# A change to a kernel

A Trainium2 kernel in raw Bass. Each change is traced through the code before it is run; then its result is given, and at the end why.

## The inputs

From the reference program:

~~~python
kernel_name = 'mk_audio_tower_d1_tok_audfeat1024_r4_abd26c'
~~~

The reference program's inputs, by name, type and shape:

~~~text
x: float32 [16, 2048, 64]
L0_tok_W: float32 [1024, 256]
L0_tok_b: float32 [256]
L0_tok_gamma: float32 [1024]
L0_tok_beta: float32 [1024]
L0_attn_W_q: float32 [512, 256]
L0_attn_W_k: float32 [512, 256]
L0_attn_W_v: float32 [256, 256]
L0_attn_W_alpha_w: float32 [512, 256]
L0_attn_W_alpha_b: float32 [512]
L0_attn_W_o: float32 [256, 256]
L0_ffn_w_red: float32 [256, 16]
L0_ffn_wg: float32 [8, 16]
L0_ffn_W1: float32 [8, 256, 512]
L0_ffn_b1: float32 [8, 512]
L0_ffn_W2: float32 [8, 512, 256]
L0_ffn_b2: float32 [8, 256]
~~~

## The kernel

This version passes the check below. Parts that the changes do not touch are left out, as marked.

~~~python
from contextlib import ExitStack
import numpy as np
import concourse.bass as bass
from concourse import mybir
F32 = mybir.dt.float32
F16 = mybir.dt.float16
I32 = mybir.dt.int32
U32 = mybir.dt.uint32
ALU = mybir.AluOpType
ACT = mybir.ActivationFunctionType
AX = mybir.AxisListType.X
P = 128
B, L, DIN = 16, 2048, 64
# ... lines 14 to 16 left out
NTOK = (L - PATCH) // STRIDE + 1
KG = GROUP // P
KC = 2 * KG
D = 256
DC = D // P
HEADS, DH = 8, 64
HD = HEADS * DH
E, FF = 8, 512
FC = FF // P
TILES = 2 * B
# ... lines 27 to 32 left out
MIXC = D + E
SLOTS = (B * NTOK + E * (P - 1)) // P
RING = 6
# ... lines 36 to 52 left out
        self.engine, self.sem, self.per = engine, sem, per
# ... lines 54 to 62 left out
def build(nc, x, tok_W, tok_b, tok_gamma, tok_beta, W_q, W_k, W_v, W_aw, W_ab, W_o,
          w_red, wg, W1, b1, W2, b2, out):
    with ExitStack() as ctx:
        def sb(name, shape, dt=F32):
            return ctx.enter_context(nc.sbuf_tensor(name, shape, dt))
        def sem(name):
            return ctx.enter_context(nc.semaphore(name))
# ... lines 70 to 73 left out
        banks = ctx.enter_context(nc.psum_tensor("banks", [P, 8, 512], F32))
        rows = sb("rows", [P, TILES, ROWT])
        vo = sb("vo", [P, TILES, MIXC])
        w1h = sb("w1h", [P, E * DC, FF], F16)
        w1l = sb("w1l", [P, E * DC, FF], F16)
# ... lines 79 to 83 left out
        ident = sb("ident", [P, P])
# ... lines 85 to 100 left out
        wtok_h = early[:, 0:1024].bitcast(F16).rearrange("p (k d) -> p k d", k=KC)
        wtok_l = early[:, 1024:2048].bitcast(F16).rearrange("p (k d) -> p k d", k=KC)
        gT_h = early[:, 2048:2562].bitcast(F16).rearrange("p (k g) -> p k g", k=KG)
        gT_l = early[:, 2562:3076].bitcast(F16).rearrange("p (k g) -> p k g", k=KG)
# ... lines 105 to 111 left out
        wqka_h = proj[:, 0:1536].bitcast(F16).rearrange("p (c o) -> p c o", c=DC)
        wqka_l = proj[:, 1536:3072].bitcast(F16).rearrange("p (c o) -> p c o", c=DC)
        wv_h = sb("wv_h", [P, DC, D], F16)
        wv_l = sb("wv_l", [P, DC, D], F16)
        wo_h = sb("wo_h", [P, DC, MIXC], F16)
        wo_l = sb("wo_l", [P, DC, MIXC], F16)
        xn = sb("xn", [P, 2, D])
        xnT_h = sb("xnT_h", [P, DC, 2 * P], F16)
        xnT_l = sb("xnT_l", [P, DC, 2 * P], F16)
        u = sb("u", [P, DC, 2 * P])
        vT_h = sb("vT_h", [P, DC, 2 * P], F16)
        vT_l = sb("vT_l", [P, DC, 2 * P], F16)
# ... lines 124 to 133 left out
        stage1 = sb("stage1", [P, 512])
# ... lines 135 to 142 left out
        for (lo, hi), home, slots_ in zip(GATE_ROWS, (early[:, 3076:4100], proj[:, 0:1024]),
# ... lines 144 to 146 left out
            gates.append(dict(n=n, a=home[0:n, 0:T], b=home[0:n, T:2 * T], m=home[0:n, 2 * T:3 * T + 1], slots=slots_[0:n],
                              b_turned=banks[0:n, 0, 0:T], a_turned=banks[0:n, 0, T:2 * T]))
# ... lines 149 to 159 left out
        def over(cols):
            nonlocal at
            at += cols
            assert at <= TILES * MIXC
            return flat[:, at - cols:at]
        lg = over(256).rearrange("p (t e) -> p t e", e=E)
        oh = over(128).bitcast(F16).rearrange("p (t e) -> p t e", e=E)
        t8 = over(256).rearrange("p (t e) -> p t e", e=E)
        cum = over(256).rearrange("p (t e) -> p t e", e=E)
        cmp8 = over(SLOTS * E).rearrange("p (i e) -> p i e", e=E)
        rt = over(32 * 4)
        mx, mw, sumexp, posf = (rt[:, 32 * i:32 * i + 32] for i in range(4))
        tiles8, magic8 = over(8), over(8)
        padded = over(10)[:, 0:E + 1]
        starts = over(10)[:, 0:E + 1]
        slotf = over(SLOTS)
        posd, magic = over(32), over(32)
        slot_of, place_of = (over(16).bitcast(F16) for _ in range(2))
        score = over(32)
        score_parts = over(32).bitcast(F16).rearrange("p (h t) -> p h t", h=2)
        in_slot = early[:, 4096:4096 + TILES * SLOTS // 2].bitcast(F16).rearrange("p (g i t) -> p g i t", g=B, t=2)
        carried = early[:, 1536:1536 + 3 * TILES * SLOTS // 2].bitcast(F16).rearrange("p (g v i t) -> p g v i t",
                                                                                     g=B, v=3, t=2)
        at_place = proj[:, 0:TILES * P // 2].bitcast(F16).rearrange("p (g j t) -> p g j t", g=B, t=2)
        found_ids = banks[:, 5, 0:SLOTS]
        found_scores = banks[:, 7, 0:2 * SLOTS].rearrange("p (v i) -> p v i", v=2)
        score_high, empty, slot_id = over(SLOTS), over(SLOTS), over(SLOTS)
        slot_score = over(SLOTS)
        gather_id = over(SLOTS).bitcast(I32)
        store_id = over(SLOTS).bitcast(I32)
# ... lines 190 to 205 stand in the diff
        ids16 = sb("ids16", [P, TILES], F16)
        rank_w = sb("rank_w", [P, E])
        rank_w16 = sb("rank_w16", [P, E], F16)
        slot_no = sb("slot_no", [P, SLOTS])
        slot_twice = sb("slot_twice", [P, SLOTS, 2], F16)
        ii = sb("ii", [P, 2 * P], I32)
        place_twice = sb("place_twice", [P, P, 2], F16)
        wred_sb = sb("wred_sb", [P, DC, 16])
# ... lines 214 to 221 left out
        router_T = wbd[0:16].rearrange("p k m -> p (k m)")[:, 0:D + E]
        names = """consts consts2 const_steps_p wload raw_in_0 raw_in_1 raw_in_2 raw_in_3 raw_in_4 misc_in tok_b_in gamma_in beta_in tok_w_in wsplit_hi wsplit_lo
            factors_done gamma_wide_ready beta_wide_ready bias_ready colsum_ready wfull_ready tokw_hi tokw_lo tokw_lo_v tok_bias_done
            router_in router_norm router_root router_steps router_prep router_t router_centre router_weights router_mm router_done out_mm out_hi out_lo
            x_in xt_ready xt_hi xt_evac gst_done gst_moved gst_steps patch_steps patch_ready patch_root tok_done h_done ln_steps var_ready rstd_ready xn_ready
            xnt_ready xhi_done xlo_done q_ready k_ready al_ready q_copied qk_done al_copied act_steps
            ln_done sp_steps sp_done vt_ready u_steps u_done vh_done vl_done vo_ready vo_copied
            w_in w_hi w_lo
# ... lines 230 to 237 stand in the diff
            return banks[:, i, 0:n]
        def apart(engine, value):
            if not isinstance(value, int):
                value = engine.snap(engine.to_reg(value))
            engine.wait_ge(s["consts"], 1)
            return value
        block = ctx.enter_context(nc.Block())
        @block.sync
        def _(sp_):
            def load_raw(m, w):
                rows_ = 4 if m < 3 else 2
                at = 4 * m if m < 3 else 12 + 2 * (m - 3)
                sp_.dma_start(raw[:, at:at + rows_, :], w.rearrange("(o p) c -> p o c", p=P)).then_inc(s[f"raw_in_{m}"], 16)
            def load_x(b):
                if not (isinstance(b, int) and b == 0):
                    sp_.wait_ge(s["xt_ready"], 2 * b)
                    sp_.wait_ge(s["gst_done"], b)
                sp_.dma_start(xg, x[b].rearrange("(j g r) c -> g j (r c)", j=2, r=STRIDE)).then_inc(s["x_in"], 16)
            def move_stats(b):
                sp_.wait_ge(s["gst_done"], b + 1)
                sp_.dma_start(gst_next[0:P - 1, :, :], gst[1:P, :, :]).then_inc(s["gst_moved"], 16)
                sp_.dma_start(gst_next[P - 1:P, 0, :], gst[0:1, 1, :]).then_inc(s["gst_moved"], 16)
            def load_expert_part(n):
                if not (isinstance(n, int) and n == 0):
                    sp_.wait_ge(s["w_lo"], 2 * n)
                sp_.dma_start(stage1[:], W1.rearrange("e (c p) f -> (e c) p f", p=P)[n]).then_inc(s["w_in"], 16)
                sp_.dma_start(stage2[:].rearrange("p (q d) -> p q d", q=2),
                              W2.rearrange("e (n q p) d -> (e n) p q d", q=2, p=P)[n]).then_inc(s["w_in"], 16)
            def load_factor(dst, factor):
                return sp_.dma_start(dst[:], factor.rearrange("(d t) -> d t", t=PATCH).unsqueeze(0)
                                     .to_broadcast([2, DIN, PATCH]))
            load_factor(gam_raw, tok_gamma).then_inc(s["gamma_in"], 16)
            sp_.dma_start(wraw[DIN:P], tok_W.rearrange("(d k t) o -> t d k o", k=KC, t=2)[1]).then_inc(s["tok_w_in"], 16)
            load_x(0)
            load_factor(bet_raw, tok_beta).then_inc(s["beta_in"], 16)
            sp_.dma_start(tok_b_wide[:], tok_b.partition_broadcast(P)).then_inc(s["tok_b_in"], 16)
# ... lines 274 to 278 left out
            sp_.dma_start(alpha_bias[:], W_ab.partition_broadcast(P)).then_inc(s["misc_in"], 16)
# ... lines 280 to 283 left out
            with sp_.Fori(3, B) as b:
# ... lines 285 to 289 left out
            def store_gates(n):
                lo, hi = GATE_ROWS[n]
                sp_.wait_ge(s["lam_slots_done"], n + 1)
                sp_.dma_start(lam_by_chunk.rearrange("c b h s -> (b h) c s")[lo:hi], gates[n]["slots"]).then_inc(s["lam_out"], 16)
                sp_.wait_ge(s["lam_done"], n + 1)
                sp_.dma_start(lam_by_head[lo:hi], gates[n]["a"]).then_inc(s["lam_out"], 16)
            store_gates(0)
            sp_.wait_ge(s["tok_done"], TILES)
            sp_.wait_ge(s["lam_out"], 32)
            def load_tile_decays(p, k, first=False):
                if not first:
                    sp_.wait_ge(s["lam_used"], 4 * p + k - 3)
                sp_.dma_start(lam_tile[:, k, :], lam_by_chunk[CT * (k % 2):CT * (k % 2) + CT, 2 * p + k // 2]
                              .rearrange("c h s -> c (h s)").unsqueeze(1).to_broadcast([CT, CH, HEADS * SPAN])
                              ).then_inc(s[f"lam_in_{k}"], 16)
            def load_head_decays(p, half, first=False):
                if not first:
                    sp_.wait_ge(s["q_done"], 2 * p + half - 1)
                sp_.dma_start(lam_head[:, half, :],
# ... lines 309 to 320 left out
            assert FIRST == 2 * 6
            for p in range(1, 4):
                load_decays(p)
            store_gates(1)
            for p in range(4, 6):
                load_decays(p)
            sp_.wait_ge(s["lam_out"], 64)
            for p in range(6, PAIRS):
# ... lines 329 to 341 stand in the diff
            pe.wait_ge(s["consts"], 1)
            def keep_busy(n):
                for _ in range(n):
                    mm(bank(6), w1h[:, 0, 0:P], w1h[:, 0, :], start=True, stop=True)
            def keep_warm(n):
                for _ in range(n):
                    mm(bank(6, P), ident[:], ident[:], start=True, stop=True)
            def column_sums():
                pe.wait_ge(s["gamma_wide_ready"], 1)
                pe.wait_ge(s["tok_w_in"], 32)
                for k in range(KC):
                    last = mm(bank(4, D), gamma_wide[:, k, :], wraw[:, k, :], start=(k == 0), stop=(k == KC - 1))
                last.then_inc(s["colsum_ready"], 1)
            def beta_row():
                pe.wait_ge(s["beta_wide_ready"], 1)
                for k in range(KC):
                    last = mm(bank(1, D), beta_wide[:, k, :], wraw[:, k, :], start=(k == 0), stop=(k == KC - 1))
                last.then_inc(s["bias_ready"], 1)
            def turn_weights(n):
                if n >= 3:
                    pe.wait_ge(s["wsplit_lo"], n - 2)
                if n < 6:
                    m, c = n // 2, n % 2
                    pe.wait_ge(s[f"raw_in_{m}"], 16)
                    for o in range(4):
                        last = tr(bank(5 + n % 3)[:, o * P:o * P + P], raw[:, 4 * m + o, c * P:c * P + P], ident[:])
                else:
                    m = n - 6
                    pe.wait_ge(s[f"raw_in_{3 + m}"], 16)
                    for c in range(DC):
                        for o in range(2):
                            last = tr(bank(5 + n % 3)[:, c * D + o * P:c * D + o * P + P],
                                      raw[:, 12 + 2 * m + o, c * P:c * P + P], ident[:])
                last.then_inc(s["wload"], 1)
            def transpose_router():
                pe.wait_ge(s["wfull_ready"], KC)
                pe.wait_ge(s["router_prep"], 1)
                for c in range(DC):
                    tr(banks[0:16, 4, c * P:c * P + P], wred_sb[:, c, :], ident[:])
                tr(banks[0:16, 4, D:D + E], wg_sb[:, :], ident[0:E, 0:E]).then_inc(s["router_t"], 1)
            def multiply_router():
                pe.wait_ge(s["router_weights"], 2)
                for c in range(DC):
                    last = mm(banks[:, 4, c * E:c * E + E], router_T[:, c * P:c * P + P], router_T[:, D:D + E],
                              start=True, stop=True)
                last.then_inc(s["router_mm"], 1)
            def multiply_out():
                pe.wait_ge(s["raw_in_4"], 16)
                pe.wait_ge(s["router_done"], 1)
                for o in range(DC):
                    for c in range(DC):
                        last = mm(banks[:, 4, o * E:o * E + E], raw[:, 14 + c, o * P:o * P + P], wrg[:, c, :],
                                  start=(c == 0), stop=(c == DC - 1))
                last.then_inc(s["out_mm"], 1)
            def transpose_x(b, j):
# ... lines 397 to 400 left out
                for k in range(KG):
                    last = tr(bank(0)[:, k * P:k * P + P], xg[:, j, k * P:k * P + P], ident[:])
                last.then_inc(s["xt_ready"], 1)
            def tokenise(b, j):
# ... lines 405 to 408 left out
                for half in range(2):
                    for k in range(KG):
# ... lines 411 to 417 left out
                        for x_, w in ((gT_h, wtok_h), (gT_h, wtok_l), (gT_l, wtok_h)):
                            last = mm(bank(2 + j, D), x_[:, k, at:at + P], w[:, KG * half + k, :],
                                      start=(half == 0 and k == 0 and x_ is gT_h and w is wtok_h),
                                      stop=(half == 1 and k == KG - 1 and x_ is gT_l))
                last.then_inc(s["tok_done"], 1)
            def transpose_xn(b):
                if not (isinstance(b, int) and b == 0):
                    pe.wait_ge(s["xlo_done"], b)
                for j in range(2):
                    pe.wait_ge(s["xn_ready"], 2 * b + j + 1)
                    for c in range(DC):
                        last = tr(bank(1)[:, c * D + j * P:c * D + j * P + P], xn[:, j, c * P:c * P + P], ident[:])
                last.then_inc(s["xnt_ready"], 1)
            def three(dst, pairs):
                n = 3 * len(pairs)
                i = 0
                for lh, ll, rh, rl in pairs:
                    for a, c in ((lh, rh), (lh, rl), (ll, rh)):
                        last = mm(dst, a, c, start=(i == 0), stop=(i == n - 1))
                        i += 1
                return last
            def project(b, j, first=False, between=None):
# ... lines 440 to 444 left out
                for m in ((1, 2, 0), (2, 0, 1))[j]:
# ... lines 446 to 454 left out
                    three(bank(4 + m), [(xnT_h[:, c, j * P:j * P + P], xnT_l[:, c, j * P:j * P + P],
                                         wqka_h[:, c, m * HD:m * HD + HD], wqka_l[:, c, m * HD:m * HD + HD])
                                        for c in range(DC)]).then_inc(s[rdy], 1)
            def project_v(b, first=False):
                if not first:
                    pe.wait_ge(s["u_done"], b)
                for o in range(DC):
                    last = three(bank(7)[:, o * D:o * D + D],
                                 [(wv_h[:, c, o * P:o * P + P], wv_l[:, c, o * P:o * P + P], xnT_h[:, c, :], xnT_l[:, c, :])
                                  for c in range(DC)])
                last.then_inc(s["vt_ready"], 1)
# ... lines 466 to 474 left out
            def project_out_last(j):
                pe.wait_ge(s["vl_done"], B)
                pe.wait_ge(s["u_done"], B)
                if j == 1:
                    pe.wait_ge(s["vo_copied"], TILES - 1)
                out_half(j, 7).then_inc(s["vo_ready"], 1)
            def turn_gates(n):
                lo, hi = GATE_ROWS[n]
                pe.wait_ge(s["sp_done"], 2 * FIRST if n == 0 else TILES)
                if n == 0:
                    pe.wait_ge(s["xt_evac"], TILES)
                else:
                    pe.wait_ge(s["gate_args"], 2)
                for k, sums in enumerate((bsum, asum)):
                    for j in range(2):
                        at = k * T + j * P
                        last = tr(banks[0:hi - lo, 0, at:at + P], sums[:, j, lo:hi], ident[:])
                last.then_inc(s["ba_ready"], 1)
# ... lines 493 to 534 left out
            def transpose_h(t):
                if t >= 2:
                    pe.wait_ge(s["ht_copied"], t - 1)
                for c in range(DC):
                    last = tr(bank((1, 5)[t % 2])[:, c * P:c * P + P], rows[:, t, 2 + c * P:2 + c * P + P], ident[:])
                last.then_inc(s["ht_ready"], 1)
            def hidden_logits(t):
                pe.wait_ge(s["ht_copied"], t + 1)
                for c in range(DC):
                    mm(bank(2 + t % 2)[:, D:MIXC], hT[:, t % 4, c * P:c * P + P], wrg[:, c, :], start=False, stop=False)
            pe.wait_ge(s["h_done"], TILES)
            pe.wait_ge(s["xlo_done"], B)
            transpose_h(0)
            pe.wait_ge(s["al_copied"], TILES)
            keep_busy(8)
            def chunk_end(p, k):
# ... lines 551 to 554 left out
                if p == PAIRS - 1 and k == 2:
                    pe.wait_ge(s["vo_copied"], TILES)
                last = mm(bank(4, MIXC), ends[:, k, :], vo[:, 4 * p + k, :], start=(k % 2 == 0), stop=(k % 2 == 1))
                if k % 2 == 1:
                    last.then_inc(s["l_ready"], 1)
            def mix(p, k):
                t = 4 * p + k
                n, j = 2 * p + k // 2, k % 2
                if not (isinstance(p, int) and t < 2):
                    pe.wait_ge(s["h2_done"], t - 1)
                pe.wait_ge(s["es_ready"], t + 1)
                mm(bank(2 + k % 2, MIXC), wbd[:, k, :], vo[:, t, :], start=True, stop=False)
# ... lines 567 to 570 left out
                mm(bank(2 + k % 2, MIXC), qst[:, n % 2, j * P:j * P + P], lst[:, n % 2, :],
                   start=False, stop=True).then_inc(s["out_ready"], 1)
            def pair(p, ahead=True):
                for k in range(4):
# ... lines 575 to 579 left out
                    if 4 * p + k + 2 < TILES:
# ... lines 581 to 584 left out
                        project_out_last(0)
                    if (p, k) == (1, 0):
                        project_out_last(1)
            pe.wait_ge(s["consts2"], 1)
            pe.wait_ge(s["qk_done"], TILES)
            transpose_h(1)
            pe.wait_ge(s["q_copied"], TILES)
            pe.wait_ge(s["vo_copied"], TILES - 2)
            for k in range(4):
# ... lines 594 to 599 stand in the diff
            mm(bank(1, 256), count_rows[:, 1, :], ohf, start=True, stop=True).then_inc(s["counts"], 1)
            mm(bank(0, 256), count_rows[:, 0, :], ohf, start=True, stop=True).then_inc(s["counts"], 1)
            keep_busy(30)
            def find(dst, v, n):
                for q in range(4):
                    if n == 1:
                        pe.wait_ge(s["places_ready"], q + 1)
                    for t in range(8 * q, 8 * q + 8):
                        last = mm(dst, at_place[:, t // 2, :, t % 2],
                                  carried[:, t // 2, v:v + n, :, t % 2].rearrange("p v i -> p (v i)"),
                                  start=(t == 0), stop=(t == TILES - 1))
                return last
            pe.wait_ge(s["carried_ready"], 1)
            find(found_ids, 0, 1).then_inc(s["found_ready"], 1)
            keep_busy(10)
            pe.wait_ge(s["carried_ready"], 3)
            find(banks[:, 7, 0:2 * SLOTS], 1, 2).then_inc(s["scores_found"], 1)
            def transpose_rows(i):
                pe.wait_ge(s["xd_ready"], i + 1)
                if i >= 1:
                    pe.wait_ge(s["xdl_done"], i)
                for c in range(DC):
                    last = tr(bank(2)[:, c * P:c * P + P], xnD[:, c * P:c * P + P], ident[:])
# ... lines 623 to 644 stand in the diff
                    pe.wait_ge(s["y_steps"], i - 1)
                for f in range(FC):
                    for a, w_ in ((gh, w2h), (gh, w2l), (gl, w2h)):
                        last = mm(bank(3 + 3 * w, D), a[:, w, f, :], w_[:, bass.ds(e * FC + f, 1), :].rearrange("p a b -> p (a b)"),
                                  start=(f == 0 and w_ is w2h and a is gh), stop=(f == FC - 1 and a is gl))
                last.then_inc(s["m2_ready"], 1)
            pe.wait_ge(s["experts_ready"], 1)
# ... lines 652 to 668 stand in the diff
            act.dma_start(wraw[0:DIN], tok_W.rearrange("(d k t) o -> t d k o", k=KC, t=2)[0]).then_inc(s["tok_w_in"], 16)
            act.dma_start(wg_sb[:], wg).then_inc(s["router_in"], 16)
            act.dma_start(wred_sb[:], w_red.rearrange("(c p) g -> p c g", p=P)).then_inc(s["router_in"], 16)
            act.preload_act_table_set("natural_log_exp_and_others")
            act.wait_ge(s["consts"], 1)
            def weights_hi(n):
                act.wait_ge(s["wload"], n + 1)
                src = bank(5 + n % 3)
# ... lines 677 to 679 left out
                else:
                    dst = (wv_h[:], wo_h[:, :, 0:D])[n - 6]
                    src = src.rearrange("p (c o) -> p c o", c=DC)
                af(dst, src, ACT.Copy, scale=WS).then_inc(s["wsplit_hi"], 1)
            def out_weights_hi():
                act.wait_ge(s["out_mm"], 1)
                af(wo_h[:, :, D:MIXC], banks[:, 4, 0:DC * E].rearrange("p (c e) -> p c e", c=DC), ACT.Copy,
                   scale=WS).then_inc(s["out_hi"], 1)
            def token_weights_hi(k):
                act.wait_ge(s["wfull_ready"], k + 1)
                af(wtok_h[:, k, :], wfull[:, k, :], ACT.Copy).then_inc(s["tokw_hi"], 1)
            steps = Steps(act, s["act_steps"], 2)
            def keep_xT(b, j):
# ... lines 693 to 695 left out
                af(gT_h[:, :, j * P:j * P + P], bank(0).rearrange("p (k g) -> p k g", k=KG), ACT.Copy,
                   scale=XS).then_inc(s["xt_hi"], 1)
            def split_xn(b):
# ... lines 699 to 701 left out
                af(xnT_h[:].rearrange("p c t -> p (c t)"), bank(1), ACT.Copy).then_inc(s["xhi_done"], 1)
            def copy_q(b, j, first=False):
# ... lines 704 to 706 left out
                af(q_sb, bank(4), ACT.Copy).then_inc(s["q_copied"], 1)
            def log_part(b, j, first=False):
# ... lines 709 to 713 left out
                steps.step(af(sp, al, ACT.Abs))
                steps.settle()
                steps.step(af(sp, sp, ACT.Exp, scale=-1.0))
                steps.settle()
                steps.end()
                af(sp, sp, ACT.Ln, bias=one_col[:]).then_inc(s["ln_done"], 1)
            def split_v(b):
# ... lines 721 to 723 left out
                af(vT_h[:].rearrange("p c t -> p (c t)"), u[:].rearrange("p c t -> p (c t)"), ACT.Identity,
                   bias=minus_veps[:]).then_inc(s["vh_done"], 1)
            def keep_vo_half(b, j, at):
                af(vo[:, bass.ds(2 * b + j, 1), :].rearrange("p t d -> p (t d)"), bank(at, MIXC), ACT.Copy,
# ... lines 728 to 737 left out
            def negate_gates(n):
                act.wait_ge(s["ba_ready"], n + 1)
                if n == 1:
                    act.wait_ge(s["al_ready"], TILES)
                af(gates[n]["a"], gates[n]["a_turned"], ACT.Copy, scale=-1.0).then_inc(s["gate_neg"], 1)
            def exp_gates(n):
                for i, name in enumerate(("a", "b")):
                    act.wait_ge(s["gate_args"], 2 * n + i + 1)
                    af(gates[n][name], gates[n][name], ACT.Exp).then_inc(s["gate_exp"], 1)
            def split_expert(n):
                act.wait_ge(s["w_in"], 32 * n + 32)
                af(w1h[:, n, :], stage1[:], ACT.Copy).then_inc(s["w_hi"], 1)
                af(w2h[:, bass.ds(2 * n, 2), :].rearrange("p q d -> p (q d)"), stage2[:], ACT.Copy).then_inc(s["w_hi"], 1)
# ... lines 751 to 791 left out
            def keep_ends(n, w):
# ... lines 793 to 795 left out
                af(lst[:, w, :], bank(4, MIXC), ACT.Copy).then_inc(s["l_copied"], 1)
            def keep_hT(t, w):
# ... lines 798 to 800 left out
                af(hT[:, w, :], bank((1, 5)[w % 2], D), ACT.Copy).then_inc(s["ht_copied"], 1)
            def store_rows(b, j):
                act.wait_ge(s["rstd2_ready"], 2 * b + j + 1)
                for start, stop in ((0, P),) if j == 0 else ((0, EVEN), (EVEN, NTOK - P)):
                    act.dma_start(token_rows[b, j * P + start:j * P + stop],
                                  rows[start:stop, bass.ds(2 * b + j, 1), 0:ROWC].rearrange("p a b -> p (a b)")
                                  ).then_inc(s["table_in"], 16)
# ... lines 808 to 840 left out
            for k in range(1, 4):
                keep_hT(TILES - 4 + k, k)
                if k < 3:
                    store_rows(B - 3, k - 1)
            store_rows(B - 2, 0)
            store_rows(B - 2, 1)
            store_rows(B - 1, 0)
            store_rows(B - 1, 1)
# ... lines 849 to 877 stand in the diff
            copy, reduce, scan = nc.vector.tensor_copy, nc.vector.tensor_reduce, nc.vector.tensor_tensor_scan
            def wide(ap, shape):
                return ap.unsqueeze(2).to_broadcast(shape)
            def repeated(ap, shape):
                return ap.unsqueeze(1).to_broadcast(shape)
            def weights_lo(n):
                dve.wait_ge(s["wsplit_hi"], n + 1)
                if n < 6:
# ... lines 886 to 889 left out
                src = bank(5 + n % 3) if n < 6 else bank(5 + n % 3).rearrange("p (c o) -> p c o", c=DC)
                stt(lo, src, WS, hi, ALU.mult, ALU.subtract).then_inc(s["wsplit_lo"], 1)
            def out_weights_lo():
                dve.wait_ge(s["out_hi"], 1)
                stt(wo_l[:, :, D:MIXC], banks[:, 4, 0:DC * E].rearrange("p (c e) -> p c e", c=DC), WS, wo_h[:, :, D:MIXC],
                    ALU.mult, ALU.subtract).then_inc(s["out_lo"], 1)
# ... lines 896 to 917 left out
            def token_weights_lo():
                for k in range(LOW_BY_POOL, KC):
                    dve.wait_ge(s["tokw_hi"], k + 1)
                    tt(wtok_l[:, k, :], wfull[:, k, :], wtok_h[:, k, :], ALU.subtract).then_inc(s["tokw_lo_v"], 1)
            def token_bias():
                dve.wait_ge(s["bias_ready"], 1)
                dve.wait_ge(s["tok_b_in"], 16)
                tt(tok_bias[:], bank(1, D), tok_b_wide[:], ALU.add).then_inc(s["tok_bias_done"], 1)
            prep = Steps(dve, s["router_steps"], 3)
            def router_norms():
                dve.wait_ge(s["router_in"], 32)
                prep.begin(0)
                prep.step(tt(wg_sq[:], wg_sb[:], wg_sb[:], ALU.mult))
# ... lines 931 to 940 left out
            def router_turned():
                dve.wait_ge(s["router_t"], 1)
                copy(router_T[:, D:D + E], banks[0:16, 4, D:D + E]).then_inc(s["router_weights"], 1)
                nc.vector.bn_stats(sm[0:16, 0:6], banks[0:16, 4, 0:D]).then_inc(s["router_centre"], 1)
# ... lines 945 to 947 left out
                ts(router_T[:, 0:D], banks[0:16, 4, 0:D], sm[0:16, 6:7], None,
                   ALU.subtract).then_inc(s["router_weights"], 1)
            def router_weights():
                dve.wait_ge(s["router_mm"], 1)
                copy(wrg[:].rearrange("p c e -> p (c e)"), banks[:, 4, 0:DC * E]).then_inc(s["router_done"], 1)
# ... lines 953 to 984 left out
            def patch_variance(b):
# ... lines 986 to 989 left out
                tt(patch_var, half_var, gap_sq, ALU.add).then_inc(s["patch_ready"], 1)
# ... lines 991 to 1011 left out
            def hidden_normal(b, j):
# ... lines 1013 to 1016 left out
                ts(xn[:, j, :], rows[:, bass.ds(t, 1), 2:ROWC].rearrange("p a b -> p (a b)"), ln_stats[:, j, 0:1],
                   ln_root[:, j, 1:2], ALU.subtract, ALU.mult).then_inc(s["xn_ready"], 1)
            def split_xT(b, j):
                dve.wait_ge(s["xt_hi"], 2 * b + j + 1)
                stt(gT_l[:, :, j * P:j * P + P], bank(0).rearrange("p (k g) -> p k g", k=KG), XS,
                    gT_h[:, :, j * P:j * P + P], ALU.mult, ALU.subtract).then_inc(s["xt_evac"], 1)
            def split_xn(b):
# ... lines 1024 to 1026 left out
                tt(xnT_l[:].rearrange("p c t -> p (c t)"), bank(1), xnT_h[:].rearrange("p c t -> p (c t)"),
                   ALU.subtract).then_inc(s["xlo_done"], 1)
# ... lines 1029 to 1063 left out
            def split_v(b):
# ... lines 1065 to 1068 left out
                stt(vT_l[:].rearrange("p c t -> p (c t)"), flat_u, V_EPS, vT_h[:].rearrange("p c t -> p (c t)"),
                    ALU.subtract, ALU.subtract).then_inc(s["vl_done"], 1)
            gsteps2 = Steps(dve, s["gate_steps"], 8)
            class Gates:
# ... lines 1073 to 1082 left out
                def arguments(self):
# ... lines 1084 to 1086 left out
                    tt(self.a, self.a, self.m[:, 1:T + 1], ALU.subtract).then_inc(s["gate_args"], 1)
                    tt(self.b, self.b_turned, self.m[:, 1:T + 1], ALU.subtract).then_inc(s["gate_args"], 1)
# ... lines 1089 to 1096 left out
                def decays(self):
# ... lines 1098 to 1102 left out
                    tt(self.a, self.a, self.b, ALU.mult).then_inc(s["lam_done"], 1)
# ... lines 1104 to 1273 left out
            def slot(p, k, left, between=None):
# ... lines 1275 to 1284 left out
                tt(row[:, 2:ROWT], bank(2 + k % 2, MIXC), row[:, 2:ROWT], ALU.add).then_inc(s["h2_done"], 1)
# ... lines 1286 to 1293 left out
                dve.wait_ge(s["h2_done"], apart(dve, t + 1))
# ... lines 1295 to 1313 left out
            T8 = [P, TILES, E]
            r = Steps(dve, s["r_steps"], 37)
            r.begin(0)
            dve.wait_ge(s["h2_done"], TILES)
            raw_lg = rows[:, :, ROWC:ROWT]
            reduce(mx, raw_lg, AX, ALU.max).then_inc(s["mx_done"], 1)
            r.step(nc.vector.memset(padded[:, 0:1], 0.0))
            dve.wait_ge(s["mx_done"], 1)
            r.step(tt(oh, raw_lg, wide(mx, T8), ALU.is_ge))
            r.settle()
            r.step(tt(oh, oh, repeated(rank_w16[:], T8), ALU.mult))
# ... lines 1325 to 1327 left out
            r.step(tt(mw, mw, valid[:], ALU.mult))
            r.settle()
            tt(oh, repeated(rank_w16[:], T8), wide(mw, T8), ALU.is_equal).then_inc(s["oh_ready"], 1)
            dve.wait_ge(s["counts"], 1)
            tot = bank(1, TILES * E).rearrange("p (t e) -> p t e", e=E)
# ... lines 1333 to 1335 left out
            r.step(ts(tiles8, cum[:, TILES - 1, :], 1.0 / P, (P - 1) / (2 * P), ALU.mult, ALU.add))
            dve.wait_ge(s["counts"], 2)
            r.step(tt(t8.rearrange("p t e -> p (t e)"), bank(0, TILES * E), cum.rearrange("p t e -> p (t e)"), ALU.add))
# ... lines 1339 to 1341 left out
            r.step(ts(padded[:, 1:E + 1], magic8, ROUND, float(P), ALU.subtract, ALU.mult))
# ... lines 1343 to 1345 left out
            r.step(tt(t8, t8, repeated(starts[:, 0:E], T8), ALU.add))
            r.settle()
            r.step(tt(t8, t8, oh, ALU.mult))
# ... lines 1349 to 1355 left out
            r.step(ts(slot_of, magic, ROUND, None, ALU.subtract))
# ... lines 1357 to 1360 left out
            TS = [P, B, SLOTS, 2]
            r.step(tt(in_slot, by_pairs(slot_of).unsqueeze(2).to_broadcast(TS),
                      slot_twice[:].unsqueeze(1).to_broadcast(TS), ALU.is_equal))
            r.settle()
            tt(carried[:, :, 0], in_slot, by_pairs(ids16[:]).unsqueeze(2).to_broadcast(TS),
               ALU.mult).then_inc(s["carried_ready"], 1)
            for q in range(4):
                four = slice(4 * q, 4 * q + 4)
                TP = [P, 4, P, 2]
                tt(at_place[:, four], by_pairs(place_of)[:, four].unsqueeze(2).to_broadcast(TP),
                   place_twice[:].unsqueeze(1).to_broadcast(TP), ALU.is_equal).then_inc(s["places_ready"], 1)
            dve.wait_ge(s["r_exp"], 1)
# ... lines 1373 to 1376 left out
            r.step(tt(score, score, valid[:], ALU.mult))
            dve.wait_ge(s["found_ready"], 1)
            ts(gather_id, found_ids, float(ID_MIDDLE), None, ALU.add).then_inc(s["route_ready"], 1)
# ... lines 1380 to 1382 left out
            r.step(tt(score_parts[:, 1], score, score_parts[:, 0], ALU.subtract))
            r.settle()
            for h in range(2):
                tt(carried[:, :, 1 + h], in_slot, by_pairs(score_parts[:, h]).unsqueeze(2).to_broadcast(TS),
                   ALU.mult).then_inc(s["carried_ready"], 1)
            S7 = [P, SLOTS, E - 1]
            r.step(tt(cmp8[:, :, 0:E - 1], wide(slot_no[:], S7), repeated(starts[:, 1:E], S7), ALU.is_ge))
# ... lines 1390 to 1392 left out
            copy(sloti, slotf).then_inc(s["experts_ready"], 1)
            def keep_scores():
                dve.wait_ge(s["scores_found"], 1)
# ... lines 1396 to 1398 left out
                r.step(tt(slot_score, found_scores[:, 1], score_high, ALU.add))
                r.settle()
                r.step(ts(empty, slot_score, 0.0, float(OUT_OF_RANGE + ID_MIDDLE), ALU.is_equal, ALU.mult))
                r.settle()
                r.end()
                tt(store_id, slot_id, empty, ALU.add).then_inc(s["slot_ids_ready"], 1)
            def norm_rows(i):
                g, w = divmod(i, RING)
                dve.wait_ge(s[f"row_in_{w}"], 16 * g + 16)
                if i >= 1:
# ... lines 1409 to 1434 stand in the diff
                    ALU.mult, ALU.add).then_inc(s["z_done"], 1)
            def finish(i):
                g, w = divmod(i, RING)
                dve.wait_ge(s["m2_ready"], i + 1)
                dve.wait_ge(s["z_done"], i + 1)
                if i >= RING:
                    dve.wait_ge(s[f"y_out_{w}"], 16 * g)
                stt(yo[:, w, :], bank(3 + 3 * (i % 2), D), slot_score[:, bass.ds(i, 1)], xr[:, w, 2:ROWC], ALU.mult,
# ... lines 1443 to 1466 stand in the diff
            g = nc.gpsimd
            ptt = g.tensor_tensor
            made = Steps(pool, s["const_steps_p"], 1000)
            made.begin(0)
            def clear(ap, value=0.0):
                made.step(g.memset(ap, value))
            def select(ap, pattern, base, cm, op, fill):
                made.settle()
# ... lines 1475 to 1477 left out
            clear(ident[:])
            select(ident[:], [[-1, P]], 0, 1, NE, 1.0)
# ... lines 1480 to 1517 left out
            for k in range(LOW_BY_POOL):
                pool.wait_ge(s["tokw_hi"], k + 1)
                ptt(wtok_l[:, k, :], wfull[:, k, :], wtok_h[:, k, :], ALU.subtract).then_inc(s["tokw_lo"], 1)
# ... lines 1521 to 1527 left out
            def expert_lo(n):
                pool.wait_ge(s["w_hi"], apart(pool, 2 * n + 1))
                ptt(w1l[:, n, :], stage1[:], w1h[:, n, :], ALU.subtract).then_inc(s["w_lo"], 1)
                pool.wait_ge(s["w_hi"], apart(pool, 2 * n + 2))
                two = lambda w: w[:, bass.ds(2 * n, 2), :].rearrange("p q d -> p (q d)")
                ptt(two(w2l), stage2[:], two(w2h), ALU.subtract).then_inc(s["w_lo"], 1)
# ... lines 1534 to 1545 left out
            made.step(g.iota(ii[:, 0:SLOTS], pattern=[[P, SLOTS]], base=0, channel_multiplier=0))
            made.settle()
            made.step(g.tensor_copy(slot_no[:], ii[:, 0:SLOTS]))
            made.settle()
            made.step(g.iota(ii[:, 0:2 * SLOTS], pattern=[[1, SLOTS], [0, 2]], base=0, channel_multiplier=0))
            made.settle()
            made.step(g.tensor_copy(slot_twice[:].rearrange("p i t -> p (i t)"), ii[:, 0:2 * SLOTS]))
# ... lines 1553 to 1558 left out
            made.step(g.iota(ii[:, 0:TILES], pattern=[[NTOK, B], [P, 2]], base=-ID_MIDDLE, channel_multiplier=1))
            made.settle()
            made.step(g.tensor_copy(ids[:], ii[:, 0:TILES]))
# ... lines 1562 to 1581 left out
            pool.wait_ge(s["mx_done"], 1)
            ptt(lg, rows[:, :, ROWC:ROWT], mx.unsqueeze(2).to_broadcast(T8), ALU.subtract).then_inc(s["lg_steps"], 1)
            pool.wait_ge(s["rstd2_ready"], TILES)
            pool.wait_ge(s["lg_steps"], 1)
            ptt(lg, lg, rows[:, :, 1:2].to_broadcast(T8), ALU.mult).then_inc(s["r_args"], 1)
            def load(i):
                pool.indirect_dma_start(xr[:, i % RING, :], None, token_rows.rearrange("b n c -> (b n) c"),
                                        bass.IndirectOffsetOnAxis(ap=gather_id[:, i:i + 1].bitcast(U32), axis=0),
                                        bounds_check=B * NTOK - 1, oob_is_err=False).then_inc(s[f"row_in_{i % RING}"], 16)
            def store(i):
                pool.indirect_dma_start(out_rows, bass.IndirectOffsetOnAxis(ap=store_id[:, i:i + 1].bitcast(U32), axis=0),
                                        yo[:, i % RING, :], None, bounds_check=B * NTOK - 1,
                                        oob_is_err=False).then_inc(s[f"y_out_{i % RING}"], 16)
            pool.wait_ge(s["table_in"], 16 * 3 * B)
            pool.wait_ge(s["route_ready"], 1)
            for i in range(RING):
                load(i)
            pool.wait_ge(s["slot_ids_ready"], 1)
# ... lines 1600 to 1624 left out
~~~

## The check

Each version is built for the chip and then run in the instruction-level simulator with its race detector on. The run must end, and the outputs must be finite and agree with the reference within bounds. A version can fail by a data race, a semaphore race, a deadlock, NaN or inf, wrong values, a read of memory that it has not written, or a refusal by the build. The simulator fills memory that was never written with NaN and refuses most reads of bytes that still belong to an earlier tile.

## Change 1, to the kernel above

~~~diff
--- before.py
+++ after.py
@@ -190,16 +190,16 @@
         sloti = over(SLOTS).bitcast(I32)
         xr = over(RING * ROWC).rearrange("p (w c) -> p w c", w=RING)
         xnD = over(D)
-        xh = over(D // 2).bitcast(F16).rearrange("p (c t) -> p c t", c=DC)
-        xl = over(D // 2).bitcast(F16).rearrange("p (c t) -> p c t", c=DC)
-        gel = over(FF)
+        xh = over(D).bitcast(F16).rearrange("p (w c t) -> p w c t", w=2, c=DC)
+        xl = over(D).bitcast(F16).rearrange("p (w c t) -> p w c t", w=2, c=DC)
+        b1_turned = over(E * FC)
         gh = over(FF).bitcast(F16).rearrange("p (w f t) -> p w f t", w=2, f=FC)
         gl = over(FF).bitcast(F16).rearrange("p (w f t) -> p w f t", w=2, f=FC)
         yo = proj[:, 0:RING * D].rearrange("p (w d) -> p w d", w=RING)
         flat_rows = rows[:].rearrange("p t c -> p (t c)")
-        b1_wide = flat_rows[:, 0:E * FF].rearrange("p (e f) -> p e f", e=E)
-        b2_wide = flat_rows[:, E * FF:E * (FF + D)].rearrange("p (e d) -> p e d", e=E)
-        pre = flat_rows[:, E * (FF + D):E * (FF + D) + 2 * FF].rearrange("p (w f) -> p w f", w=2)
+        b2_wide = flat_rows[:, 0:E * D].rearrange("p (e d) -> p e d", e=E)
+        gel = flat_rows[:, E * D:E * D + 2 * FF].rearrange("p (w f t) -> p w f t", w=2, f=FC)
+        b1_rows = stage1[0:E * FC, 0:P]
         valid = sb("valid", [P, TILES])
         zeros = sb("zeros", [P, TILES])
         ids = sb("ids", [P, TILES])
@@ -230,8 +230,8 @@
             ba_ready gate_steps gate_neg gate_exp gate_args lam_done lam_slots_done lam_out
             lam_in_0 lam_in_1 lam_in_2 lam_in_3 lam_used wsum_ready ends_ready es_ready l_ready l_copied out_ready h2_done h2_steps rstd2_ready
             ht_ready ht_copied lam_head_in_0 lam_head_in_1 q_done
-            r_steps r_args r_exp oh_ready counts route_ready slot_ids_ready experts_ready carried_ready places_ready found_ready scores_found mx_done lg_steps table_in biases_in
-            row_in_0 row_in_1 row_in_2 row_in_3 row_in_4 row_in_5 xd_ready xdt_ready xdh_done xdl_done m1_ready pre_done z_done gelu_done gt_ready gh_done g_done
+            r_steps r_args r_exp oh_ready counts route_ready slot_ids_ready experts_ready carried_ready places_ready found_ready scores_found mx_done lg_steps table_in b1_in b1_mm b1_kept b2_in
+            row_in_0 row_in_1 row_in_2 row_in_3 row_in_4 row_in_5 xd_ready xdt_ready xdh_done xdl_done m1_ready z_done gelu_done gh_done g_done
             m2_ready y_steps y_out_0 y_out_1 y_out_2 y_out_3 y_out_4 y_out_5""".split()
         s = {n: sem(n) for n in names}
         def bank(i, n=512):
@@ -329,13 +329,13 @@
                 load_decays(p)
             for half in range(2):
                 load_head_decays(PAIRS - 1, half)
+            sp_.wait_ge(s["w_lo"], 2 * B)
+            sp_.dma_start(b1_rows, b1.rearrange("e (f p) -> (e f) p", p=P)).then_inc(s["b1_in"], 16)
             sp_.wait_ge(s["table_in"], 16 * 3 * B)
             sp_.wait_ge(s["oh_ready"], 1)
             sp_.wait_ge(s["r_args"], 1)
-            sp_.dma_start(b1_wide.rearrange("p e f -> p (e f)"), b1.rearrange("e f -> (e f)").partition_broadcast(P)
-                          ).then_inc(s["biases_in"], 16)
             sp_.dma_start(b2_wide.rearrange("p e d -> p (e d)"), b2.rearrange("e d -> (e d)").partition_broadcast(P)
-                          ).then_inc(s["biases_in"], 16)
+                          ).then_inc(s["b2_in"], 16)
         @block.tensor
         def _(pe):
             mm, tr = nc.tensor.matmul, nc.tensor.transpose
@@ -594,6 +594,8 @@
                 chunk_end(0, k)
             for p in range(PAIRS):
                 pair(p, ahead=p < PAIRS - 1)
+            pe.wait_ge(s["b1_in"], 16)
+            tr(bank(4, E * FC), b1_rows, ident[0:E * FC, 0:E * FC]).then_inc(s["b1_mm"], 1)
             keep_busy(14)
             pe.wait_ge(s["oh_ready"], 1)
             ohf = oh.rearrange("p t e -> p (t e)")
@@ -623,22 +625,17 @@
                 last.then_inc(s["xdt_ready"], 1)
             def expert_of(i):
                 return pe.value_load(sloti[0:1, bass.ds(i, 1)], min_val=0, max_val=E - 1)
-            def up(i, e):
+            def up(i, v, e):
                 pe.wait_ge(s["xdl_done"], i + 1)
-                if i >= 1:
-                    pe.wait_ge(s["pre_done"], i)
-                for c in range(DC):
-                    for x_, w in ((xh, w1h), (xh, w1l), (xl, w1h)):
-                        last = mm(bank(0), x_[:, c, :], w[:, bass.ds(e * DC + c, 1), :].rearrange("p a b -> p (a b)"),
-                                  start=(c == 0 and w is w1h and x_ is xh), stop=(c == DC - 1 and x_ is xl))
-                last.then_inc(s["m1_ready"], 1)
-            def transpose_gelu(i, w):
-                pe.wait_ge(s["gelu_done"], i + 1)
                 if i >= 2:
-                    pe.wait_ge(s["g_done"], i - 1)
+                    pe.wait_ge(s["gelu_done"], FC * (i - 1))
                 for f in range(FC):
-                    last = tr(bank(4 + w)[:, f * P:f * P + P], gel[:, f * P:f * P + P], ident[:])
-                last.then_inc(s["gt_ready"], 1)
+                    for c in range(DC):
+                        for w, x_ in ((w1h, xh), (w1l, xh), (w1h, xl)):
+                            last = mm(bank(v)[:, f * P:f * P + P],
+                                      w[:, bass.ds(e * DC + c, 1), f * P:f * P + P].rearrange("p a b -> p (a b)"), x_[:, v, c, :],
+                                      start=(c == 0 and w is w1h and x_ is xh), stop=(c == DC - 1 and x_ is xl))
+                    last.then_inc(s["m1_ready"], 1)
             def down(i, w, e):
                 pe.wait_ge(s["g_done"], i + 1)
                 if i >= 2:
@@ -652,17 +649,13 @@
             transpose_rows(0)
             experts = {0: expert_of(0)}
             for i in range(SLOTS):
-                up(i, experts[i])
                 if i + 1 < SLOTS:
                     experts[i + 1] = expert_of(i + 1)
                     transpose_rows(i + 1)
+                up(i, i % 2, experts[i])
                 if i >= 1:
-                    transpose_gelu(i - 1, (i - 1) % 2)
-                if i >= 2:
-                    down(i - 2, i % 2, experts[i - 2])
-            transpose_gelu(SLOTS - 1, (SLOTS - 1) % 2)
-            for i in (SLOTS - 2, SLOTS - 1):
-                down(i, i % 2, experts[i])
+                    down(i - 1, (i - 1) % 2, experts[i - 1])
+            down(SLOTS - 1, (SLOTS - 1) % 2, experts[SLOTS - 1])
         @block.scalar
         def _(act):
             af = nc.scalar.activation
@@ -849,29 +842,39 @@
             act.wait_ge(s["r_args"], 1)
             af(lg.rearrange("p t e -> p (t e)"), lg.rearrange("p t e -> p (t e)"), ACT.Exp).then_inc(s["r_exp"], 1)
             act.preload_act_table_set("gelu_and_others")
-            def split_rows(i):
+            act.wait_ge(s["b1_mm"], 1)
+            act.wait_ge(s["h2_done"], TILES)
+            af(b1_turned, bank(4, E * FC), ACT.Copy).then_inc(s["b1_kept"], 1)
+            def split_rows(i, w):
                 act.wait_ge(s["xdt_ready"], i + 1)
-                if i >= 1:
-                    act.wait_ge(s["m1_ready"], i)
-                af(xh.rearrange("p c t -> p (c t)"), bank(2, D), ACT.Copy).then_inc(s["xdh_done"], 1)
-            def gelu(i, w):
-                act.wait_ge(s["pre_done"], i + 1)
-                if i >= 1:
-                    act.wait_ge(s["gt_ready"], i)
-                af(gel, pre[:, w, :], ACT.Gelu).then_inc(s["gelu_done"], 1)
+                if i >= 2:
+                    act.wait_ge(s["m1_ready"], FC * (i - 1))
+                af(xh[:, w].rearrange("p c t -> p (c t)"), bank(2, D), ACT.Copy).then_inc(s["xdh_done"], 1)
+            def expert_of(i):
+                return act.value_load(sloti[0:1, bass.ds(i, 1)], min_val=0, max_val=E - 1)
+            def gelu(i, w, e):
+                if i >= 2:
+                    act.wait_ge(s["g_done"], i - 1)
+                for f in range(FC):
+                    act.wait_ge(s["m1_ready"], FC * i + f + 1)
+                    af(gel[:, w, f, :], bank(w)[:, f * P:f * P + P], ACT.Gelu,
+                       bias=b1_turned[:, bass.ds(e * FC + f, 1)]).then_inc(s["gelu_done"], 1)
             def split_gelu(i, w):
-                act.wait_ge(s["gt_ready"], i + 1)
+                act.wait_ge(s["gelu_done"], FC * i + FC)
                 if i >= 2:
                     act.wait_ge(s["m2_ready"], i - 1)
-                af(gh[:, w].rearrange("p f t -> p (f t)"), bank(4 + w), ACT.Copy).then_inc(s["gh_done"], 1)
-            split_rows(0)
+                af(gh[:, w].rearrange("p f t -> p (f t)"), gel[:, w].rearrange("p f t -> p (f t)"),
+                   ACT.Copy).then_inc(s["gh_done"], 1)
+            split_rows(0, 0)
+            act.wait_ge(s["experts_ready"], 1)
+            act.wait_ge(s["b1_kept"], 1)
+            act.wait_ge(s["table_in"], 16 * 3 * B)
             for i in range(SLOTS):
+                e = expert_of(i)
                 if i + 1 < SLOTS:
-                    split_rows(i + 1)
-                if i >= 1:
-                    split_gelu(i - 1, (i - 1) % 2)
-                gelu(i, i % 2)
-            split_gelu(SLOTS - 1, (SLOTS - 1) % 2)
+                    split_rows(i + 1, (i + 1) % 2)
+                gelu(i, i % 2, e)
+                split_gelu(i, i % 2)
         @block.vector
         def _(dve):
             tt, ts, stt = nc.vector.tensor_tensor, nc.vector.tensor_scalar, nc.vector.scalar_tensor_tensor
@@ -1409,26 +1412,20 @@
                     dve.wait_ge(s["xdt_ready"], i)
                 ts(xnD, xr[:, w, 2:ROWC], xr[:, w, 0:1], xr[:, w, 1:2], ALU.subtract,
                    ALU.mult).then_inc(s["xd_ready"], 1)
-            def split_rows(i):
+            def split_rows(i, w):
                 dve.wait_ge(s["xdh_done"], i + 1)
-                if i >= 1:
-                    dve.wait_ge(s["m1_ready"], i)
-                tt(xl.rearrange("p c t -> p (c t)"), bank(2, D), xh.rearrange("p c t -> p (c t)"),
+                if i >= 2:
+                    dve.wait_ge(s["m1_ready"], FC * (i - 1))
+                tt(xl[:, w].rearrange("p c t -> p (c t)"), bank(2, D), xh[:, w].rearrange("p c t -> p (c t)"),
                    ALU.subtract).then_inc(s["xdl_done"], 1)
             def split_gelu(i, w):
                 dve.wait_ge(s["gh_done"], i + 1)
                 if i >= 2:
                     dve.wait_ge(s["m2_ready"], i - 1)
-                tt(gl[:, w].rearrange("p f t -> p (f t)"), bank(4 + w), gh[:, w].rearrange("p f t -> p (f t)"),
-                   ALU.subtract).then_inc(s["g_done"], 1)
+                tt(gl[:, w].rearrange("p f t -> p (f t)"), gel[:, w].rearrange("p f t -> p (f t)"),
+                   gh[:, w].rearrange("p f t -> p (f t)"), ALU.subtract).then_inc(s["g_done"], 1)
             def expert_of(i):
                 return dve.value_load(sloti[0:1, bass.ds(i, 1)], min_val=0, max_val=E - 1)
-            def add_bias(i, w, e):
-                dve.wait_ge(s["m1_ready"], i + 1)
-                if i >= 2:
-                    dve.wait_ge(s["gelu_done"], i - 1)
-                tt(pre[:, w, :], bank(0), b1_wide[:, bass.ds(e, 1), :].rearrange("p a b -> p (a b)"),
-                   ALU.add).then_inc(s["pre_done"], 1)
             def scaled_bias(i, w, e):
                 row = xr[:, w, 2:ROWC]
                 stt(row, b2_wide[:, bass.ds(e, 1), :].rearrange("p a b -> p (a b)"), slot_score[:, bass.ds(i, 1)], row,
@@ -1443,24 +1440,20 @@
                     ALU.add).then_inc(s["y_steps"], 1)
             dve.wait_ge(s["experts_ready"], 1)
             norm_rows(0)
-            split_rows(0)
+            split_rows(0, 0)
             norm_rows(1)
             keep_scores()
-            dve.wait_ge(s["biases_in"], 32)
+            dve.wait_ge(s["b2_in"], 16)
             for i in range(SLOTS):
                 e = expert_of(i)
-                add_bias(i, i % 2, e)
                 if i + 1 < SLOTS:
-                    split_rows(i + 1)
-                scaled_bias(i, i % RING, e)
-                if i >= 1:
-                    split_gelu(i - 1, (i - 1) % 2)
+                    split_rows(i + 1, (i + 1) % 2)
                 if i + 2 < SLOTS:
                     norm_rows(i + 2)
-                if i >= 2:
-                    finish(i - 2)
-            split_gelu(SLOTS - 1, (SLOTS - 1) % 2)
-            finish(SLOTS - 2)
+                scaled_bias(i, i % RING, e)
+                split_gelu(i, i % 2)
+                if i >= 1:
+                    finish(i - 1)
             finish(SLOTS - 1)
         @block.gpsimd
         def _(pool):
~~~

### Trace

1. The diff, in order.
 - Layout: `xh`, `xl` get two slots (`w=2`); `gel` moves from `over(FF)` to `flat_rows` columns 2048..3071, two slots; `b1_turned = over(32)`; `b1_wide` and `pre` go; `b2_wide` moves to columns 0..2047; `b1_rows = stage1[0:32, 0:128]`.
 - Semaphores: `biases_in`, `pre_done`, `gt_ready` go; `b1_in`, `b1_mm`, `b1_kept`, `b2_in` come.
 - Sync: waits `w_lo` 32 and loads `b1_rows`; `b2` is loaded after the old waits.
 - Tensor: one transpose to bank 4 after the pairs; `up` writes bank `v` (0 or 1) transposed, with an increment per `f`; `transpose_gelu` goes.
 - Scalar: bank 4 goes to `b1_turned`; `gelu` reads bank `w` per `f`; the splits use slots.
 - Vector: `add_bias` goes; `split_gelu` reads `gel` from SBUF; `finish` lags by one.

2. Space. The `over` columns change by +128 +128 −512 +32 = −224, so the `assert at <= TILES * MIXC` is no nearer. In `rows`, the old end was 8·768 + 1024 = 7168 and the new end is 2048 + 1024 = 3072. Both fit.

3. `b1_rows`. Does the load overwrite `stage1` while it is read? `w_lo` rises by 2 for each of 16 parts, to 32 = `2 * B`. Each `w_lo` increment follows a Pool operation that waited on `w_hi`, so Scalar's read of `stage1` came first. The transpose waits `b1_in` 16, takes [32,128] with `ident[0:32, 0:32]`, and writes [128,32]. Column `e*4+f` then holds b1 at `f*128+p`, which is what `bias=b1_turned[:, bass.ds(e * FC + f, 1)]` selects.

4. Bank 4 before that transpose. Could the last `keep_ends` still be reading it? The last `mix` consumes `lst`, which `keep_ends` fills from bank 4, but the waits of `mix` at 567 to 570 are left out. Nothing printed shows a fault, so no finding rests here. Scalar reads the transpose after `b1_mm` 1.

5. `b1_turned` lies over `vo`. Scalar waits `h2_done` TILES before writing. Each `h2_done` comes from a Vector add of the finished `mix` bank, so the last matmul on `vo` has ended.

6. `gel` and `b2_wide` over `rows`. Scalar waits `table_in` 16·3·16 = 768 (all row stores), `r_args` (the Pool reads) and `experts_ready` (after Vector's reads of `raw_lg`). Sync keeps `table_in`, `oh_ready` and `r_args` before `b2`. Vector waits `b2_in` 16 before its first `scaled_bias`. No stale use shows.

7. Waits of the new pipeline, FC = 4.
 - Trip 0: Tensor has transposed row 0, then transposes row 1 (needs `xd_ready` 2 and `xdl_done` 1; Vector has given both by `norm_rows(1)`), then `up(0, 0)`. Scalar's `split_rows(1, 1)` needs `xdt_ready` 2. There is no cycle.
 - Trip 5: `split_rows(6, 0)` waits `m1_ready` 20, that is, parts 0 to 4, so slot 0's last reader, `up(4)`, is done. `up(5)` waits `gelu_done` 16, parts 0 to 3, so bank 1 is drained of part 3. `split_gelu(5)` waits `m2_ready` 4; `down(3)` ran in Tensor trip 4. `gelu(5)` waits `g_done` 4, freeing `gel` slot 1.
 - Last: `down(SLOTS-1)` needs `g_done` SLOTS, given by Vector's last trip before `finish(SLOTS - 1)`. The order ends.

8. Numerics of `up`. Lhs `w1` [d, 128 f-columns] and rhs `x_` [d, 128 tokens] give [f, token], the layout `down` takes from `gh[:, w, f, :]`. `start` falls only on `c==0, w1h, xh`, `stop` on `c==1, xl`. Four groups share a bank. The Trainium skill (PSUM page) says a first matmul clears the written bits of the whole bank on the quadrants it touches, not the data. Does that break an open group? Each `f` finishes its 6 matmuls before the next opens, so only closed sums lose their bits. The values hold.

9. Banks 0 and 1 before part 0. `tot` (bank 1) and bank 0 are read by Vector ahead of `copy(sloti, slotf).then_inc(s["experts_ready"], 1)`, and Tensor waits `experts_ready`. Part 0 and part 1 start clean. Banks 3 and 6 for `down`, 2 for the transposes, and 5 and 7 for the finds stay apart from 0 and 1.

10. Inside one part: which bank is Tensor writing while Scalar reads? Tensor runs `for f in range(FC)`, all to `bank(v)[:, f * P:f * P + P]`, with `last.then_inc(s["m1_ready"], 1)` inside the loop. Scalar runs `act.wait_ge(s["m1_ready"], FC * i + f + 1)` then reads `bank(w)[:, f * P:f * P + P]`, and `w` equals `v`, both `i % 2`.
 - Part 0: after 6 matmuls into bank 0 columns 0..127, `m1_ready` = 1. Scalar may start reading columns 0..127 of bank 0. Tensor has no wait before f = 1 and writes columns 128..255 of the same bank, on all 128 partitions.
 - The only wait against Scalar in `up` is `gelu_done >= FC * (i - 1)` with `i >= 2`, which concerns the part two back. Nothing orders the write of f = 1, 2 or 3 with the read of f = 0.
 - Columns are disjoint, so bytes do not overlap. Does that close it? The Trainium skill's PSUM page says a TensorE write and a ScalarE read of one bank and quadrant at the same time raise `PSUM_COLLISION` even at disjoint columns, and the guard must be by bank and quadrant, not address. All four quadrants are shared here.

11. Can the overlap be avoided by timing? In part 0, Scalar has its earlier waits (`table_in`, `experts_ready`) and may arrive late, after all 16-plus matmuls. In later parts Scalar waits on `m1_ready` itself whenever Tensor is behind, and one read of 128 columns takes as long as several 128-column matmuls. In any case no semaphore orders the pair, and the fault is in the ordering. Contrast the old code: `add_bias` read bank 0 after the whole of `up`, and `up` waited `pre_done`.

12. Other readers of shared banks: bank 2 is read by Scalar, then by Vector after `xdh_done`, and rewritten after `xdl_done`; ordered. `gel` is SBUF, and its second readers go through `gelu_done` and `gh_done`. No further fault.

13. Weighing. Layout, counts, values and termination hold as printed. The fault is step 10: Tensor writing columns f+1 of bank 0 or 1 while Scalar reads columns f of that bank, unordered on every part. A bank conflict is the forecast, met first in the early parts of the expert loop. The remaining doubt is whether the check judges at bank grain or by bytes.

Verdict before the run: it fails with a data race (chance of passing: 22 in 100).

### Result

The version failed with a data race.

~~~text
PsumBankConflict: PSUM bank conflict (core 0): Activation READ(banks) and the earlier PE WRITE(banks) both use PSUM bank 0, partitions 0-31, and nothing orders them: the earlier instruction is PE instruction #2370 and engine Activation is only synchronized with PE instructions through #2364.
Prior Instruction I-1612 :  PE Matmult out=[dt.float32@banks_set+128:[[4096, 128], [1, 128]]] in=[dt.float16@vo_set+7936:[[16896, 128], [1, 128]], dt.float16@w1h_set:R[PE_tmp_1606][[8192, 128], [1, 128]]] start_tensor_calc=False stop_tensor_calc=True tile_size=(128, 128) tile_position=(0, 0)  update:S[m1_ready]++1
Current Instruction I-8334 : ACT Activation out=[dt.float32@rows_set+2048:[[8512, 128], [1, 128]]] in=[dt.float32@banks_set:[[4096, 128], [1, 128]], dt.float32@vo_set:R[Activation_tmp_8332][[8448, 128], [1, 1]], 1, 0] func=ActivationFunctionType.Gelu  update:S[gelu_done]++1
~~~

## Trying a fix

Step 10 found it. PE #2370, the last matmul of f = 1 (`banks_set+128`), sits six matmuls after #2364, the end of f = 0 that Activation's Gelu waited for. Both use bank 0. Scalar has to wait for all FC groups of the part.

~~~diff
--- before.py
+++ after.py
@@ -856,6 +856,6 @@
                 if i >= 2:
                     act.wait_ge(s["g_done"], i - 1)
+                act.wait_ge(s["m1_ready"], FC * i + FC)
                 for f in range(FC):
-                    act.wait_ge(s["m1_ready"], FC * i + f + 1)
                     af(gel[:, w, f, :], bank(w)[:, f * P:f * P + P], ACT.Gelu,
                        bias=b1_turned[:, bass.ds(e * FC + f, 1)]).then_inc(s["gelu_done"], 1)
~~~

`FC * i + FC` counts every group of part i, so no write of `up(i)` is left when Gelu reads. `up(i + 1)` uses the other bank, and `up(i + 2)` waits `gelu_done` at `FC * (i + 1)`, all reads of part i. `up(i)` never needs `gelu(i)`, so no cycle arises. Counts and space are unchanged. What remains is a later fault hidden by this stop, in the reuse of `rows` or in the left-out Pool lines. Chance of passing: 88 in 100.

The patched version passed the check.

The pass confirms that one wait for all `FC` groups of part i, placed before the loop, orders Scalar's reads after the writes to that bank; the patched version was not run on a chip. The patch cures the fault. It gives up the overlap of Gelu with the remaining groups of its own part, while that with `up(i + 1)` in the other bank stays possible. The feared later fault in `rows` did not show.

## Why change 1 failed

The deciding rule is the Trainium skill's PSUM page, which the message applies: guard by bank and quadrant, not by address. It measured wrong data as well as the error for such overlaps, so on a chip the kernel could end with `PSUM_COLLISION` and wrong values if the accesses overlap; that was not run for this kernel. Before the change, `m1_ready` rose once, after all of `up`, and `pre_done` held back the next part.

The trace in hindsight. Step 10 decided it. One count is loose: step 11 says "all 16-plus matmuls", and a part has exactly 4 × 6 = 24. The -224 columns, the 768 for `table_in`, and the 20, 16 and 4 for trip 5 recount correctly.

Step 4 met left-out lines around `keep_ends` and `mix` and drew no finding. Step 13's doubt is settled: for these two engines' accesses to PSUM the check judges by bank and quadrant, not by bytes. The patched version runs the same `b1_rows` and `b1_turned` code and passes, so no second fault is shown there.

To carry over. When a change moves a completion increment inside a loop so that a reader starts earlier, check that the writer's remaining groups lie in other PSUM banks (or quadrants) or are ordered against the read by a semaphore, because disjoint columns of one bank do not separate two engines.
